# A change to a kernel

A Trainium2 kernel in raw Bass. Each change is traced through the code before it is run; then its result is given, and at the end why.

## The inputs

From the reference program:

~~~python
kernel_name = 'mk_sandwich_d2_jaxref_r8_29ce76'
~~~

The reference program's inputs, by name, type and shape:

~~~text
L0_attn_x: float32 [2, 2048, 128]
L0_attn_Wxproj: float32 [96, 128]
L0_attn_Wdt: float32 [1, 64]
L0_attn_bdt: float32 [1]
L0_attn_Wxs: float32 [16, 128]
L0_attn_A_log: float32 [1, 16]
L0_attn_Wout: float32 [128, 16]
L0_attn_Dp: float32 [128]
L0_ffn_Wg: float32 [8, 128]
L0_ffn_W1: float32 [8, 256, 128]
L0_ffn_W2: float32 [8, 128, 256]
L0_ffn_W3: float32 [8, 256, 128]
L1_attn_gamma: float32 [128]
L1_attn_w_q: float32 [128, 128]
L1_attn_w_kv: float32 [128, 256]
L1_attn_w_out: float32 [128, 128]
L1_ffn_Wg: float32 [8, 128, 512]
L1_ffn_Wu: float32 [8, 128, 512]
L1_ffn_Wd: float32 [8, 512, 128]
L1_ffn_Wr: float32 [128, 8]
~~~

## The kernel

This version passes the check below. Parts that the changes do not touch are left out, as marked.

~~~python
from contextlib import ExitStack
import numpy as np
import concourse.bass as bass
from concourse import mybir
from concourse.bass import ds
F32 = mybir.dt.float32
U32 = mybir.dt.uint32
I32 = mybir.dt.int32
BF16 = mybir.dt.bfloat16
ALU = mybir.AluOpType
ACT = mybir.ActivationFunctionType
AX = mybir.AxisListType
P = 128
NB, L, D = 2, 2048, 128
T = NB * L // P
TB = T // NB
CH = 4
J = TB // CH
W = J * P
NS = 16
E0, CAP, H0 = 8, NB * L // 8, 256
EPS = 1e-5
SEG = NB * L // 16
HD, DH = 8, 16
KW = 24
GR = NB * CH
HALF = DH // 2
VW = HD * (DH + 1)
PRODS = HD * P + HD * HALF
PW = PRODS + 1 + P
NF = 1 + P + HALF + DH
KF = NF + HALF
NKV = P + HD * KW
E1, H1 = 8, 512
NT = 2 * NB * L // P + E1 - 1
ROUNDS = 15
LEAD = 1
ROWS = D + E0
class Tally:
    def __init__(self, eng, sem):
        self.eng, self.sem, self.base, self.i, self.per, self.k = eng, sem, 0, 0, 0, 0
    def begin(self, i, per):
        self.i, self.per, self.k = i, per, 0
    def end(self, trips):
        assert self.k == self.per or trips == 1, (self.k, self.per)
        self.base += trips * self.k
        self.i, self.per, self.k = 0, 0, 0
    def mark(self, ins):
        ins.then_inc(self.sem, 1)
        self.k += 1
        return self.k
    def wait(self, k=None):
        self.eng.wait_ge(self.sem, LEAD + self.i * self.per + (self.base + (self.k if k is None else k)))
def program(nc, inp, outs):
    with ExitStack() as ctx:
        def sb(name, shape, dt=F32):
            return ctx.enter_context(nc.sbuf_tensor(name, shape, dt))
        leading = []
        def sem(name):
            leading.append(ctx.enter_context(nc.semaphore(name)))
            return leading[-1]
        def sw_sem(name):
            return ctx.enter_context(nc.semaphore(name))
        bank = [ctx.enter_context(nc.psum_tensor(f"bank{i}", [P, 512], F32)) for i in range(8)]
        x1row_dram = nc.dram_tensor("x1row_dram", [T * P, ROWS], F32, kind="Internal").ap()
        score_dram = nc.dram_tensor("score_dram", [E0, T * P], F32, kind="Internal").ap()
        list_dram = nc.dram_tensor("list_dram", [E0 * CAP], I32, kind="Internal").ap()
        sum_dram = nc.dram_tensor("sum_dram", [T * P, D], F32, kind="Internal").ap()
        x3row_dram = nc.dram_tensor("x3row_dram", [T * P, D], F32, kind="Internal").ap()
        y_dram = nc.dram_tensor("y_dram", [2 * T * P + NT * P, D], F32, kind="Internal").ap()
        CON = ("wa", "wxp", "wdt", "bdt", "alog", "wout", "dp", "ident", "wg0")
        LATER = ("blk", "tri", "bits", "low_bit", "iota", "pcol", "tile128", "emask", "wqkv", "gamma", "wo", "wr",
                 "mask_head", "twice", "tri128", "iota_t", "slot_pad", "choice128", "rev8")
        X = sb("X", [P, NB, CH, W])
# ... lines 75 to 78 left out
        def part(at, n, dt=F32):
            v = arena[:, at:at + n]
            return v if dt == F32 else v.bitcast(dt)
        arena2 = sb("arena2", [P, 2848])
        def small(at, n):
            return arena2[:, at:at + n]
# ... lines 85 to 93 left out
        st = sb("st", [P, NB, J, 6])
        mv = sb("mv", [P, NB, J, 2])
        ve = sb("ve", [P, NB, J])
        rstd = sb("rstd", [P, NB, J])
        nmr = sb("nmr", [P, NB, J])
        mvx = sb("mvx", [P, NB, J, 2])
        vex = sb("vex", [P, NB, J])
# ... lines 101 to 107 left out
        gate = sb("gate", [P, 1])
        yn = sb("yn", [P, NB, J, P])
        fin = xnf[:].rearrange("p u (c j d) -> p u c j d", c=2, j=J)
        row = sb("row", [P, NB, J, D])
# ... lines 112 to 151 left out
        xrT = part(3584, 2 * D).rearrange("p (u n) -> p u n", u=2)
        yr = part(3840, 4 * D).rearrange("p (u n) -> p u n", u=4)
        one_lo = part(0, T * P, BF16).rearrange("p (c t n) -> p c t n", c=2, t=T)
        one_hi = part(T * P, 3 * T * NT, BF16).rearrange("p (c k t n) -> p c k t n", c=2, k=3, t=T)
        iota_tb = part(T * P + 3 * T * NT, P // 2, BF16)
        slot_b = part(T * P + 3 * T * NT + P // 2, 2 * T, BF16).rearrange("p (k c t) -> p k c t", k=2, c=2)
        choice_b = part(T * P + 3 * T * NT + P // 2 + 2 * T, T, BF16).rearrange("p (c t) -> p c t", c=2)
        wqkv = sb("wqkv", [P, NKV + P])
        gamma = sb("gamma", [P, 1])
        wo = sb("wo", [P, P])
        wr = sb("wr", [P, E1])
        wgu = sb("wgu", [P, E1, 2 * H1])
        vx = small(0, J * VW).rearrange("p (k h e) -> p k h e", k=J, h=HD)
        kx = part(6144, J * HD * KF).rearrange("p (k h f) -> p k h f", k=J, h=HD)
        sums = part(6144 + J * HD * KF, NB * 2 * NF).rearrange("p (b g f) -> p b g f", b=NB, g=2)
        by_pair = part(6144 + J * HD * KF + NB * 2 * NF, NB * 2 * (HD * HALF + 1)).rearrange("p (b g n) -> p b g n", b=NB, g=2)
        by_one = part(6144 + J * HD * KF + NB * 2 * (NF + HD * HALF + 1), NB * 2 * P).rearrange("p (b g n) -> p b g n", b=NB,
                                                                                           g=2)
        zerob = sb("zerob", [P, 512], BF16)
        state = small(0, NB * (HD + 2) * VW).rearrange("p (b k n) -> p b k n", b=NB, k=HD + 2)
        mask_head = sb("mask_head", [P, 2, HD])
        shift1 = sb("shift1", [P, GR, J])
        twice = sb("twice", [P, 1])
        rden = small(NB * (HD + 2) * VW, 32).rearrange("p (k n) -> p k n", k=2)
        oT = sb("oT", [P, W])
        tri128 = sb("tri128", [P, P])
        iota_t = sb("iota_t", [P, P])
        slot_pad = sb("slot_pad", [P, NT])
        choice128 = sb("choice128", [P, 2, T])
        rev8 = sb("rev8", [P, E1])
        lg = part(13600, 256).rearrange("p (t e) -> p t e", t=T)
        oh = part(11264, 512).rearrange("p (c t e) -> p c t e", c=2, t=T)
        tmp = part(11776, 256).rearrange("p (t e) -> p t e", t=T)
        both = part(12032, 256).rearrange("p (e t) -> p e t", e=E1)
        scan = part(12288, 256).rearrange("p (e t) -> p e t", e=E1)
        off = sb("off", [P, 4, E1])
        offi = sb("offi", [P, E1], I32)
        top = sb("top", [P, 2, T])
        wts = sb("wts", [P, 2, T])
        slot = sb("slot", [P, 2, T])
        sloti = sb("sloti", [P, 2, 2, T], I32)
        ftile = sb("ftile", [1, NT, E1])
        ftf = sb("ftf", [1, NT])
# ... lines 195 to 325 left out
        s_later = sem("later_constants_loaded")
        s_fill = sem("constants_filled")
        s_dvech = sem("dve_chain")
        s_actch = sem("act_chain")
        s_wdt = sem("wdt_product")
        s_wa = sem("wa_ready")
        s_ea = sem("exp_alog")
        a_var = sem("a_var")
        a_rstd = sem("a_rstd")
        a_xnmr = sem("a_shift")
        a_xn = sem("a_xn")
        a_xt_ps = sem("a_xt_in_psum")
        a_xt = sem("a_xt")
        a_proj = sem("a_proj")
        a_lz = sem("a_softplus_parts")
        a_dt = sem("a_dt")
        a_bar = sem("a_bar")
        a_hc = sem("a_hc")
        a_y = sem("a_y")
        a_yvar = sem("a_y_var")
        a_yrstd = sem("a_y_rstd")
        a_ynmr = sem("a_y_shift")
        a_yn = sem("a_yn")
        a_x1var = sem("a_x1_var")
        a_x1rstd = sem("a_x1_rstd")
        a_x1n = sem("a_x1n")
        a_x1t_ps = sem("a_x1t_in_psum")
        a_x1t = sem("a_x1t")
        a_st_ps = sem("a_score_rows_in_psum")
        a_st = sem("a_score_rows")
        a_rowst = sem("a_rows_stored")
        a_scst = sem("a_scores_stored")
        s_out = sem("out_stored")
        def chunks(step):
            for c in range(-2, CH):
                step(c)
        def at_least(eng, signal, n):
            if n > 0:
                eng.wait_ge(signal, LEAD + n)
        def early(g, n):
            return isinstance(g.n, int) and g.n < n
        class Tile:
            def __init__(self, i, k):
                self.n, self.lap, self.ring, self.pair = 4 * i + k, i + k // 4, k % 4, k % 2
        def pipeline(eng, count, step, lead, lag, chain=None, per=0):
            def alone(s):
                if chain:
                    chain.begin(0, 0)
                step(lambda d: Tile(0, s + d) if 0 <= s + d < count else None)
                if chain:
                    chain.end(1)
# ... lines 377 to 388 left out
        QKV = (1, 2, 5, 6)
        TURNED = ((0, 1), (2, 5))
        QUARTERS = [(c, slice(h * T // 2, (h + 1) * T // 2)) for c in range(2) for h in range(2)]
        class Group:
            def __init__(self, i, k):
                self.n, self.b, self.trip = 2 * i + k, k % 2, i + k // 2
                self.place = CH * self.b + self.trip
        def groups(eng, step, lead, lag, first, chain=None, per=0):
            def alone(s):
                if chain:
                    chain.begin(0, 0)
                step(lambda d: Group(0, s + d) if 0 <= s + d < GR else None)
                if chain:
                    chain.end(1)
            last = first + (GR - lead - first) // 2 * 2
            for s in range(-lead, first):
                alone(s)
            with eng.Fori(0, (last - first) // 2) as i:
                if chain:
                    chain.begin(i, 2 * per)
                for k in range(first, first + 2):
                    step(lambda d: Group(i, k + d))
                if chain:
                    chain.end((last - first) // 2)
            for s in range(last, GR + lag):
                alone(s)
        block = ctx.enter_context(nc.Block())
# ... lines 416 to 418 left out
        sc_d = score_dram.rearrange("e (b c w) -> c e b w", b=NB, c=CH)
        Xv = X[:, :, :, :].rearrange("p b c (j d) -> p c b j d", j=J)
        @block.sync
        def _(sp):
# ... lines 423 to 426 left out
            for c in range(CH):
                for b in range(NB):
                    sp.dma_start(Xv[:, c, b], x_d[c, :, b]).then_inc(s_x[c], 16)
            for name in LATER:
                sp.dma_start(tiles[name][:], inp[name]).then_inc(s_later, 16)
# ... lines 432 to 453 left out
            def load_sums(at):
                g = at(0)
                if g:
                    if not early(g, 2):
                        sp.wait_ge(d_x2, LEAD + g.n - 1)
                    sp.dma_start(acc[:, g.b], sum_l[ds(g.place, 1)].rearrange("o p j d -> (o p) j d")).then_inc(d_acc[g.b], 16)
                    if early(g, 2) and g.b:
                        sp.dma_start(wd, inp["wd"]).then_inc(s_w1, 16)
            groups(sp, load_sums, 0, 0, 2)
            row3_d = x3row_dram.rearrange("(g j p) d -> g p j d", j=J, p=P)
            def store_rows(at):
                g = at(0)
                if g:
                    sp.wait_ge(q_row, LEAD + g.n + 1)
                    sp.dma_start(row3_d[ds(g.place, 1)].rearrange("o p j d -> (o p) j d"),
                                 row[:, g.b]).then_inc(q_rowst[g.b], 16)
            groups(sp, store_rows, 0, 0, 0)
# ... lines 471 to 475 left out
            def results(at):
                g, l = at(2), at(-1)
                if g:
                    if not early(g, 2):
                        sp.wait_ge(g_sum, LEAD + g.n - 1)
                    for c in range(2):
                        sp.dma_start(fin[:, g.b, c], y_l[ds(g.place, 1), :, c].rearrange("o p j d -> (o p) j d")).then_inc(
                            g_y[g.b], 16)
                if l:
                    sp.wait_ge(g_out, LEAD + l.n + 1)
                    sp.dma_start(out_l[ds(l.place, 1)].rearrange("o p j d -> (o p) j d"),
                                 x_l[:, ds(l.place, 1)].rearrange("p o j d -> p (o j) d")).then_inc(s_out, 16)
            groups(sp, results, 2, 1, 2)
            sp.wait_ge(s_out, LEAD + 16 * NB * CH)
        @block.gpsimd
        def _(pool):
# ... lines 492 to 498 left out
            def factors(c):
                for b in range(NB):
                    if c + 2 < CH:
                        pool.wait_ge(a_var, LEAD + (c + 2) * 2 + b + 1)
                        nc.gpsimd.tensor_tensor(rstdx[:, b], vex[:, b], mhalf[:, 0:J], ALU.pow).then_inc(a_rstd, 1)
                for var, done in ((a_yvar, a_yrstd), (a_x1var, a_x1rstd)):
                    for b in range(NB):
                        if c >= 0:
                            pool.wait_ge(var, LEAD + c * 2 + b + 1)
                            nc.gpsimd.tensor_tensor(rstd[:, b], ve[:, b], mhalf[:, 0:J], ALU.pow).then_inc(done, 1)
            chunks(factors)
            for t in range(T // 4):
# ... lines 511 to 514 left out
            def pool_gate(n):
                pc.wait()
                pc.mark(nc.gpsimd.tensor_tensor(pgate[:, n:n + 1], ones[:, 0:1], ones[:, 0:1], ALU.add))
# ... lines 518 to 543 left out
            def power(u, wait, n, done, count=J):
                pool.wait_ge(wait, LEAD + n)
                nc.gpsimd.tensor_tensor(rstd[:, u], ve[:, u], mhalf[:, 0:J], ALU.pow).then_inc(done, 1)
            def key_pass(at):
                g = at(1)
                if g:
                    if not early(g, 2):
                        pool.wait_ge(d_xn, LEAD + g.n - 1)
                    power(g.b, d_fvar, g.n + 1, d_frstd)
                    power(g.b, d_xvar, g.n + 1, d_xrstd)
            groups(pool, key_pass, 1, 0, 2)
            def query_pass(at):
                n, m, l, k = at(1), at(0), at(-1), at(-2)
                def query_pairs(a, j):
                    if a:
                        if not early(a, 1):
                            pool.wait_ge(q_trps, LEAD + 3 * (J * (a.n - 1) + (j + 1)))
                        t = J * a.place + j
                        q = q_all[:, ds(t, 1)].rearrange("p o n -> p (o n)")
                        nc.gpsimd.tensor_tensor(prod[:, j, HD * P:PRODS], q[:, 0:HD * HALF], q[:, HD * HALF:2 * HD * HALF],
                                                ALU.mult)
                        nc.gpsimd.tensor_copy(prod[:, j, PRODS + 1:], q[:, 0:P]).then_inc(q_pairs, 1)
# ... lines 566 to 571 left out
                if l:
                    if not early(l, 2):
                        pool.wait_ge(q_row, LEAD + l.n - 1)
                    power(l.b, q_yvar, l.n + 1, q_yrstd)
            pool.wait_ge(d_added, LEAD + J * GR)
            groups(pool, query_pass, 1, 3, 3)
            pool.wait_ge(r_lists, LEAD + 2)
            for u in range(2):
# ... lines 580 to 601 left out
            def last_factor(at):
                g = at(0)
                if g:
                    if not early(g, 2):
                        pool.wait_ge(g_yn, LEAD + g.n - 1)
                    power(g.b, g_var, g.n + 1, g_rstd)
            groups(pool, last_factor, 0, 0, 2)
        @block.scalar
        def _(act):
            ch = Tally(act, s_actch)
            tiles = dict(wa=wa, wxp=wxp, wdt=wdt, bdt=bdt, alog=negA, wout=wout, dp=dp, ident=ident, wg0=wg0)
            for name in CON:
                act.dma_start(tiles[name][:], inp[name]).then_inc(s_const, 16)
            act.wait_ge(s_alog, LEAD + 1)
            nc.scalar.activation(negA[:], negA[:], ACT.Exp).then_inc(s_ea, 1)
            act.wait_ge(s_fill, LEAD + 1)
            ch.begin(0, 0)
            def map_a(c):
                if 0 <= c + 1 < CH:
                    act.wait_ge(a_dt, LEAD + c + 2)
                    at_least(act, a_hc, c + 1)
                    nc.scalar.activation(abar[:], dz[:], ACT.Exp).then_inc(a_bar, 1)
                for b in range(NB):
                    if c >= 0:
                        act.wait_ge(a_ynmr, LEAD + c * 2 + b + 1)
                        for j in range(J):
                            last = nc.scalar.activation(yn[:, b, j], bank[3 + b][:, j * P:(j + 1) * P], ACT.Identity,
                                                        bias=nmr[:, b, j:j + 1], scale=rstd[:, b, j:j + 1])
                        last.then_inc(a_yn, 1)
                for b in range(NB):
                    if c + 2 < CH:
                        act.wait_ge(a_xnmr, LEAD + (c + 2) * 2 + b + 1)
                        at_least(act, a_xt_ps, (c + 1) * 2 + b + 1)
                        for j in range(J):
                            last = nc.scalar.activation(xn[:, b, j], Xv[:, c + 2, b, j], ACT.Identity,
                                                        bias=nmrx[:, b, j:j + 1], scale=rstdx[:, b, j:j + 1])
                        last.then_inc(a_xn, 1)
                for b in range(NB):
                    if c + 2 < CH:
                        act.wait_ge(a_xt_ps, LEAD + (c + 2) * 2 + b + 1)
                        at_least(act, a_y, (c + 1) * 2)
                        nc.scalar.activation(xnTA[:, c % 2, b], bank[b][:], ACT.Copy).then_inc(a_xt, 1)
                if c + 2 < CH:
                    act.wait_ge(a_proj, LEAD + c + 3)
                    at_least(act, a_dt, c + 2)
                    z = bank[2][0:32, :]
                    ch.mark(nc.scalar.activation(az[:], z, ACT.Abs, bias=bdt[:, 0:1]))
                    nc.scalar.activation(rz[:], z, ACT.Relu, bias=bdt[:, 0:1])
                    ch.wait()
                    ch.mark(nc.scalar.activation(ez[:], az[:], ACT.Exp, scale=-1.0))
                    ch.wait()
                    nc.scalar.activation(lz[:], ez[:], ACT.Ln, bias=ones[0:32, 0:1]).then_inc(a_lz, 1)
                for b in range(NB):
                    if c >= 0:
                        act.wait_ge(a_x1t_ps, LEAD + c * 2 + b + 1)
                        at_least(act, a_st_ps, c * 2)
                        nc.scalar.activation(x1T[:, b], bank[5 + b][:], ACT.Copy).then_inc(a_x1t, 1)
                for b in range(NB):
                    if c >= 0:
                        act.wait_ge(a_st_ps, LEAD + c * 2 + b + 1)
                        at_least(act, a_scst, 16 * c)
                        nc.scalar.activation(sT[:, b], bank[b][0:E0, :], ACT.Copy).then_inc(a_st, 1)
            chunks(map_a)
            ch.end(1)
            act.wait_ge(c_mxps, LEAD + 2)
            nc.scalar.activation(base[:, 2:3], bank[4][:, 0:1], ACT.Copy, scale=-1.0).then_inc(c_ex, 1)
            act.wait_ge(c_ex, LEAD + 1)
            nc.scalar.activation(hit[:], srch[:], ACT.Exp, bias=base[:, 2:3]).then_inc(c_ex, 1)
            for q in range(2):
                act.wait_ge(c_hot, LEAD + 2 * q + 1)
                half = slice(q * T // 2, (q + 1) * T // 2)
                nc.scalar.activation(valP[:, half].rearrange("p t e n -> p (t e n)"),
                                     oneB[:, half].rearrange("p t e n -> p (t e n)"), ACT.Copy,
                                     scale=pcol[:, 0:1]).then_inc(c_valp, 1)
            def move0(at):
                n, m, o = at(1), at(0), at(-1)
# ... lines 678 to 691 left out
            def normalise(out, src, b):
                for j in range(J):
                    last = nc.scalar.activation(out(j), src(j), ACT.Identity, bias=nmr[:, b, j:j + 1], scale=rstd[:, b, j:j + 1])
                return last
            def tokens(g):
                return lambda j: X[:].rearrange("p b c (j d) -> p (b c) j d", j=J)[:, ds(g.place, 1), j].rearrange(
                    "p o d -> p (o d)")
            def key_pass(at):
                g, m = at(1), at(0)
                def evict(j):
                    if m:
                        act.wait_ge(d_qkv, LEAD + J * m.n + (j + 1))
                        if not early(m, 1):
                            act.wait_ge(d_added, LEAD + J * (m.n - 1) + (j + 1))
                        qkv, kept = bank[QKV[j]], q_all[:, ds(J * m.place + j, 1)].rearrange("p o n -> p (o n)")
                        nc.scalar.activation(kx[:, j, :, 1 + P + HALF:], qkv[:, P:NKV].rearrange("p (h n) -> p h n", h=HD),
                                             ACT.Copy).then_inc(d_kv, 1)
                        nc.scalar.activation(vx[:, j, :, 1:], qkv[:, 0:P].rearrange("p (h e) -> p h e", h=HD), ACT.Copy)
                        nc.scalar.activation(kept[:, 0:P], qkv[:, NKV:NKV + P], ACT.Copy)
                        nc.scalar.activation(kept[:, P:], qkv[:, NKV:NKV + HD * HALF], ACT.Copy).then_inc(d_kv, 1)
# ... lines 712 to 715 left out
                if g:
# ... lines 717 to 723 left out
                    nc.scalar.activation(xnT[:, g.b], bank[0][:], ACT.Copy).then_inc(d_xt, 1)
            groups(act, key_pass, 1, 0, 2)
            def query_pass(at):
                m, l, k = at(0), at(-1), at(-2)
                def evict(j):
                    if m:
                        t = J * m.n + j
                        if not (early(m, 1) and j < 2):
                            act.wait_ge(q_num, LEAD + t - 1)
                        for h in range(2):
                            act.wait_ge(q_trps, LEAD + 3 * t + (h + 1))
                            nc.scalar.activation(prodT[:, j % 2, 512 * h:512 * (h + 1)], bank[h][:], ACT.Copy).then_inc(q_tr, 1)
                        act.wait_ge(q_trps, LEAD + 3 * t + 3)
                        nc.scalar.activation(prodT[0:HD * HALF + 1, j % 2, HD * P:HD * P + P],
                                             bank[2][0:HD * HALF + 1, P:2 * P], ACT.Copy)
                        nc.scalar.activation(prodT[:, j % 2, HD * P + P:], bank[2][:, 0:P], ACT.Copy).then_inc(q_tr, 1)
                evict(0)
                if k:
                    act.wait_ge(q_ynmr, LEAD + k.n + 1)
                    normalise(lambda j: yn[:, k.b, j], lambda j: bank[6][:, j * P:(j + 1) * P], k.b).then_inc(q_yn, 1)
                evict(1)
                if l:
# ... lines 746 to 757 left out
                if k:
                    act.wait_ge(q_rtps, LEAD + k.n + 1)
                    nc.scalar.activation(x1T[:, 0], bank[7][:], ACT.Copy).then_inc(q_rt, 1)
            groups(act, query_pass, 0, 2, 4)
            act.wait_ge(r_choices, LEAD + 2)
            nc.scalar.activation(top[:, 1], top[:, 1], ACT.Exp).then_inc(f_weights, 1)
            for q, (c, t) in enumerate(QUARTERS):
                act.wait_ge(r_one_hots, LEAD + 2 * q + 1)
                nc.scalar.activation(one_hi[:, c, 1, t].rearrange("p t n -> p (t n)"),
                                     one_hi[:, c, 0, t].rearrange("p t n -> p (t n)"), ACT.Copy,
                                     scale=pcol[:, 0:1]).then_inc(r_places, 1)
            def move(at):
                n, m, o = at(1), at(0), at(-1)
# ... lines 771 to 784 left out
            def finish(at):
                n, m = at(1), at(0)
                if n:
                    act.wait_ge(g_y[n.b], LEAD + 32 * n.trip + 32)
                    for j in range(J):
                        last = nc.scalar.activation(fin[:, n.b, 0, j], fin[:, n.b, 0, j], ACT.Copy,
                                                    scale=wts[:, 0, ds(J * n.place + j, 1)])
                    last.then_inc(g_first, 1)
                if m:
                    act.wait_ge(g_nmr, LEAD + m.n + 1)
                    normalise(lambda j: yn[:, m.b, j], lambda j: yn[:, m.b, j], m.b).then_inc(g_yn, 1)
            groups(act, finish, 1, 0, 2)
        @block.vector
        def _(dve):
            ch = Tally(dve, s_dvech)
            def stats(src, b, mean_var, out, ready):
                nc.vector.memset(gate[:], 0.0)
                for j in range(J):
                    last = nc.vector.bn_stats(st[:, b, j], src(j))
                ch.mark(last)
                ch.wait()
                nc.vector.memset(gate[:], 0.0)
                for j in range(J):
                    last = nc.vector.bn_aggr(mean_var[:, b, j], st[:, b, j])
                ch.mark(last)
                ch.wait()
                nc.vector.tensor_scalar(out[:, b], mean_var[:, b, :, 1], EPS, None, ALU.add).then_inc(ready, 1)
            ch.begin(0, 0)
            def first_stats(c):
                for b in range(NB):
                    dve.wait_ge(s_x[c], LEAD + 32)
                    at_least(dve, a_xn, (c - 1) * 2 + b + 1)
                    stats(lambda j: Xv[:, c, b, j], b, mvx, vex, a_var)
            dve.wait_ge(s_out, LEAD + 0)
            first_stats(0)
# ... lines 820 to 825 left out
            nc.vector.tensor_copy(wa[:, 0, 0:NS], bank[7][:, 0:NS])
            nc.vector.tensor_copy(wa[:, 1, NS:2 * NS], bank[7][:, 0:NS]).then_inc(s_wa, 1)
            PJ = bank[2]
            def vector_a(c):
                if -1 <= c < CH - 2:
                    first_stats(c + 2)
                if 0 <= c + 1 < CH:
                    dve.wait_ge(a_lz, LEAD + c + 2)
                    ch.mark(nc.vector.tensor_scalar(dz[:], ez[:], 1.0, 1.0, ALU.add, ALU.subtract))
                    ch.wait()
                    ch.mark(nc.vector.tensor_tensor(dz[:], ez[:], dz[:], ALU.subtract))
                    ch.wait()
                    ch.mark(nc.vector.tensor_tensor(dz[:], dz[:], lz[:], ALU.add))
                    ch.wait()
                    ch.mark(nc.vector.tensor_tensor(dtt[:], dz[:], rz[:], ALU.add))
                    ch.wait()
                    nc.vector.tensor_scalar(dz[:], dtt[:], negA[:, 0:1], -200.0, ALU.mult, ALU.max).then_inc(a_dt, 1)
                if c >= 0:
                    for b in range(NB):
                        dve.wait_ge(a_y, LEAD + c * 2 + b + 1)
                        stats(lambda j: bank[3 + b][:, j * P:(j + 1) * P], b, mv, ve, a_yvar)
                    for b in range(NB):
                        dve.wait_ge(a_yrstd, LEAD + c * 2 + b + 1)
                        nc.vector.scalar_tensor_tensor(nmr[:, b], mv[:, b, :, 0], -1.0, rstd[:, b], ALU.mult,
                                                       ALU.mult).then_inc(a_ynmr, 1)
                for b in range(NB):
                    if c + 2 < CH:
                        dve.wait_ge(a_rstd, LEAD + (c + 2) * 2 + b + 1)
                        at_least(dve, a_xn, (c + 1) * 2 + b + 1)
                        nc.vector.scalar_tensor_tensor(nmrx[:, b], mvx[:, b, :, 0], -1.0, rstdx[:, b], ALU.mult,
                                                       ALU.mult).then_inc(a_xnmr, 1)
                if 0 <= c + 1 < CH:
                    ch.mark(nc.vector.tensor_tensor(bx[:], dtt[:], PJ[32:64, :], ALU.mult))
                    ch.wait()
                    ch.mark(nc.vector.tensor_tensor(bx[:], bx[:], PJ[96:128, :], ALU.mult))
                    ch.wait()
                    dve.wait_ge(a_bar, LEAD + c + 2)
                    ch.mark(nc.vector.tensor_tensor_scan(hh[:], abar[:], bx[:], carry[:, 0:1], ALU.mult, ALU.add))
                    ch.wait()
                    nc.vector.tensor_copy(carry[:], hh[:, W - 1:W])
                    at_least(dve, a_y, (c + 1) * 2)
                    nc.vector.tensor_tensor(hc[:], hh[:], PJ[64:96, :], ALU.mult).then_inc(a_hc, 1)
                if c >= 0:
                    for b in range(NB):
                        dve.wait_ge(a_yn, LEAD + c * 2 + b + 1)
                        xc = Xv[:, c, b]
                        ch.mark(nc.vector.tensor_tensor(xc, xc, yn[:, b], ALU.add))
                        ch.wait()
                        stats(lambda j: Xv[:, c, b, j], b, mv, ve, a_x1var)
                    for b in range(NB):
                        dve.wait_ge(a_x1rstd, LEAD + c * 2 + b + 1)
                        at_least(dve, a_rowst, c * 32)
                        for j in range(J):
                            last = nc.vector.tensor_scalar(row[:, b, j], Xv[:, c, b, j], mv[:, b, j, 0:1],
                                                           rstd[:, b, j:j + 1], ALU.subtract, ALU.mult)
                        last.then_inc(a_x1n, 1)
            chunks(vector_a)
            ch.end(1)
            dve.wait_ge(s_later, LEAD + 16 * len(LATER))
            total = bank[7]
            def count(thr, out, junk):
                return nc.vector.tensor_scalar(junk[:], srch[:], thr.bitcast(F32), None, ALU.is_ge, ALU.add, accum_out=out)
            ch.begin(0, 3)
            ch.mark(nc.vector.memset(step[:], 0))
            ch.wait()
            dve.wait_ge(c_srch, LEAD + 16)
            count(step[:], cntb[:, 0:1], hit).then_inc(c_cnt, 1)
            dve.wait_ge(c_tot, LEAD + 1)
            ch.mark(nc.vector.tensor_scalar(step[:].bitcast(I32), total[:, 0:1], float(CAP), -1.0, ALU.is_lt, ALU.mult))
            ch.wait()
            ch.mark(nc.vector.tensor_tensor(cand[:, 0], bits[:, 0], step[:].to_broadcast([P, 4]), ALU.bitwise_xor))
            ch.wait()
            ch.end(1)
            def two_bits(r, at):
# ... lines 900 to 1030 left out
            def stats1(src, u, ready):
# ... lines 1032 to 1037 left out
                for j in range(J):
                    last = nc.vector.bn_aggr(mv[:, u, j], st[:, u, j])
                ch.mark(last)
                ch.wait()
                last = nc.vector.tensor_scalar(ve[:, u], mv[:, u, :, 1], EPS, None, ALU.add)
                if ready is not None:
                    last.then_inc(ready, 1)
# ... lines 1045 to 1047 left out
            def products(j, src, done):
                partitions = list(src.ap)[0]
                first = bass.AP(tensor=src.tensor, offset=src.offset, ap=[partitions, (1, HD), (0, HALF), (HD, DH)])
                second = bass.AP(tensor=src.tensor, offset=src.offset, ap=[partitions, (1, HD), (HD, HALF), (HD, DH)])
                nc.vector.tensor_tensor(prod[:, j, 0:HD * P].rearrange("p (h d i) -> p h d i", h=HD, d=HALF),
                                        first, second, ALU.mult).then_inc(done, 1)
            def shift(u, wait, n, done):
                dve.wait_ge(wait, LEAD + n)
                nc.vector.scalar_tensor_tensor(nmr[:, u], mv[:, u, :, 0], -1.0, rstd[:, u], ALU.mult,
                                               ALU.mult).then_inc(done, 1)
            xl = X[:].rearrange("p b c (j d) -> p (b c) j d", j=J)
# ... lines 1059 to 1064 left out
            def key_pass(at):
                g, m, l = at(1), at(0), at(-1)
                def key_products(a, j):
                    if a:
                        dve.wait_ge(d_kv, LEAD + 2 * (J * a.n + j) + 1)
                        if not early(a, 1):
                            dve.wait_ge(d_added, LEAD + J * (a.n - 1) + (j + 1))
                        k = kx[:, j, :, 1 + P + HALF:]
                        partitions = list(k.ap)[0]
                        first = bass.AP(tensor=k.tensor, offset=k.offset, ap=[partitions, (KF, HD), (0, HALF), (1, DH)])
                        second = bass.AP(tensor=k.tensor, offset=k.offset, ap=[partitions, (KF, HD), (1, HALF), (1, DH)])
                        nc.vector.tensor_tensor(kx[:, j, :, 1:1 + P].rearrange("p h (d i) -> p h d i", d=HALF), first, second,
                                                ALU.mult)
                        nc.vector.tensor_tensor(kx[:, j, :, 1 + P:1 + P + HALF], k[:, :, 0:HALF], k[:, :, HALF:DH],
                                                ALU.mult).then_inc(d_prod, 1)
                if g:
                    dve.wait_ge(d_acc[g.b], LEAD + 16 * g.trip + 16)
                    stats1(lambda j: acc[:, g.b, j], g.b, d_fvar)
                key_products(l, 3)
                if g:
                    dve.wait_ge(d_frstd, LEAD + g.n + 1)
                    nc.vector.scalar_tensor_tensor(shift1[:, ds(g.place, 1)].rearrange("p o j -> p (o j)"), mv[:, g.b, :, 0],
                                                   -1.0, rstd[:, g.b], ALU.mult, ALU.mult)
                    for j in range(J):
                        xc = xl[:, ds(g.place, 1), j].rearrange("p o d -> p (o d)")
                        last = nc.vector.scalar_tensor_tensor(xc, acc[:, g.b, j], rstd[:, g.b, j:j + 1], xc, ALU.mult, ALU.add)
                    last.then_inc(d_x2, 1)
                key_products(m, 0)
                if g:
                    dve.wait_ge(d_x2, LEAD + g.n + 1)
                    stats1(lambda j: xl[:, ds(g.place, 1), j].rearrange("p o d -> p (o d)"), g.b, None)
                    nc.vector.scalar_tensor_tensor(ve[:, g.b], ve[:, g.b], 1e-24 / D, mv[:, g.b, :, 1], ALU.mult,
                                                   ALU.max).then_inc(d_xvar, 1)
                key_products(m, 1)
                if g:
                    shift(g.b, d_xrstd, g.n + 1, d_xnmr)
                key_products(m, 2)
            groups(dve, key_pass, 1, 1, 2, ch, 5)
            dve.wait_ge(d_added, LEAD + J * GR)
            ch.begin(0, 0)
            nc.vector.memset(prod[:, :, PRODS:PRODS + 1], 1.0)
            nc.vector.memset(state[:, :, 0:HD], 0.0)
            for b in range(NB):
                ch.mark(nc.vector.tensor_copy(sums[:, b].rearrange("p g f -> p (g f)"), bank[3 + b][:, 0:2 * NF]))
                ch.wait()
                nc.vector.tensor_tensor(by_pair[:, b, :, 0:HD * HALF].rearrange("p g (f h) -> p g f h", h=HD),
                                        sums[:, b, :, 1 + P:1 + P + HALF].unsqueeze(3).to_broadcast([P, 2, HALF, HD]),
                                        mask_head[:].unsqueeze(2).to_broadcast([P, 2, HALF, HD]), ALU.mult)
                nc.vector.tensor_copy(by_pair[:, b, :, HD * HALF:], sums[:, b, :, 0:1])
                nc.vector.tensor_tensor(by_one[:, b].rearrange("p g (f h) -> p g f h", h=HD),
                                        sums[:, b, :, 1 + P + HALF:].unsqueeze(3).to_broadcast([P, 2, DH, HD]),
                                        mask_head[:].unsqueeze(2).to_broadcast([P, 2, DH, HD]), ALU.mult).then_inc(d_sums, 1)
            n = HD * HALF + 1
            for b in range(NB):
                dve.wait_ge(d_turned, LEAD + b + 1)
                def by_head(where, at_, rows=P):
                    return where[0:rows, at_:at_ + 2 * P].rearrange("p (h e) -> p h e", h=HD)[:, :, 0:DH + 1]
                own = bass.AP(tensor=state.tensor, offset=state[:, b].offset,
                              ap=[list(state.ap)[0], (VW + DH + 1, HD), (1, DH + 1)])
# ... lines 1124 to 1129 left out
            def query_pass(at):
                n, m, l, k, o = at(1), at(0), at(-1), at(-2), at(-3)
                def query_products(a, j):
                    if a:
                        if not early(a, 1):
                            dve.wait_ge(q_trps, LEAD + 3 * (J * (a.n - 1) + (j + 1)))
                        products(j, q_all[:, ds(J * a.place + j, 1)].rearrange("p o n -> p (o n)"), q_prod)
                def divide(g, half):
                    if g:
# ... lines 1139 to 1152 left out
                if k:
                    dve.wait_ge(q_yrstd, LEAD + k.n + 1)
                    ch.mark(nc.vector.scalar_tensor_tensor(nmr[:, k.b], mv[:, k.b, :, 0], -1.0, rstd[:, k.b], ALU.mult,
                                                           ALU.mult))
                    ch.wait()
                    nc.vector.tensor_tensor(nmr[:, k.b], nmr[:, k.b], shift1[:, ds(k.place, 1)].rearrange("p o j -> p (o j)"),
                                            ALU.add).then_inc(q_ynmr, 1)
                query_products(m, 3)
                if k:
                    dve.wait_ge(q_yn, LEAD + k.n + 1)
                    xc = xl[:, ds(k.place, 1)].rearrange("p o j d -> p (o j) d")
                    ch.mark(nc.vector.tensor_tensor(xc, xc, yn[:, k.b], ALU.add))
                    ch.wait()
                    stats1(lambda j: xl[:, ds(k.place, 1), j].rearrange("p o d -> p (o d)"), k.b, q_xvar)
                if o:
                    dve.wait_ge(q_lg, LEAD + o.n + 1)
                    nc.vector.tensor_copy(lg[:, ds(J * o.place, J)], bank[7][:, 0:J * E1].rearrange(
                        "p (j e) -> p j e", j=J)).then_inc(q_lgc, 1)
                query_products(n, 0)
# ... lines 1172 to 1175 left out
                if l:
# ... lines 1177 to 1179 left out
                    stats1(lambda j: bank[6][:, j * P:(j + 1) * P], l.b, q_yvar)
            groups(dve, query_pass, 1, 3, 3, ch, 10)
            dve.wait_ge(q_lgc, LEAD + NB * CH)
            ch.begin(0, 0)
            def do(ins):
                ch.mark(ins)
                ch.wait()
# ... lines 1187 to 1227 left out
            def across(v, n):
                return v.unsqueeze(2).to_broadcast([P, T // 2, n])
            def along(v):
                return v.unsqueeze(1).to_broadcast([P, T // 2, v.shape[-1]])
# ... lines 1232 to 1265 left out
            def finish(at):
                m, l = at(0), at(-1)
                if m:
# ... lines 1269 to 1272 left out
                    for j in range(J):
                        last = nc.vector.scalar_tensor_tensor(yn[:, m.b, j], fin[:, m.b, 1, j],
                                                              wts[:, 1, ds(J * m.place + j, 1)], fin[:, m.b, 0, j], ALU.mult,
                                                              ALU.add)
                    last.then_inc(g_sum, 1)
                    dve.wait_ge(g_sum, LEAD + m.n + 1)
                    stats1(lambda j: yn[:, m.b, j], m.b, g_var)
                if l:
                    dve.wait_ge(g_yn, LEAD + l.n + 1)
                    xc = xl[:, ds(l.place, 1)].rearrange("p o j d -> p (o j) d")
                    nc.vector.tensor_tensor(xc, xc, yn[:, l.b], ALU.add).then_inc(g_out, 1)
                if m:
                    shift(m.b, g_rstd, m.n + 1, g_nmr)
            groups(dve, finish, 0, 1, 2, ch, 2)
        @block.tensor
        def _(pe):
            for each in leading:
                pe.sem_inc(each, LEAD)
            pe.wait_ge(s_const, LEAD + 16 * len(CON))
            nc.tensor.matmul(bank[7][:, 0:NS], wxp[:], wdt[:], start=True, stop=True).then_inc(s_wdt, 1)
            pe.wait_ge(s_wa, LEAD + 1)
            def products_a(c):
                def outputs(b):
                    if 0 <= c + 1 < CH:
                        pe.wait_ge(a_hc, LEAD + c + 2)
                        at_least(pe, a_yn, (c + 1) * 2)
                        for j in range(J):
                            y = bank[3 + b][:, j * P:(j + 1) * P]
                            nc.tensor.matmul(y, xnTA[:, (c + 1) % 2, b, j * P:(j + 1) * P], diagD[:], start=True, stop=False)
                            last = nc.tensor.matmul(y, hc[:, j * P:(j + 1) * P], wout[:, b], start=False, stop=True)
                        last.then_inc(a_y, 1)
                for b in range(NB):
                    if c + 2 < CH:
                        pe.wait_ge(a_xn, LEAD + (c + 2) * 2 + b + 1)
                        at_least(pe, a_st, c * 2)
                        at_least(pe, a_xt, (c + 2) * 2)
                        for j in range(J):
                            last = nc.tensor.transpose(bank[b][:, j * P:(j + 1) * P], xn[:, b, j], ident[:])
                        last.then_inc(a_xt_ps, 1)
                if c + 2 < CH:
                    at_least(pe, a_hc, c + 2)
                    for b in range(NB):
                        pe.wait_ge(a_xt, LEAD + (c + 2) * 2 + b + 1)
                        last = nc.tensor.matmul(bank[2][:], wa[:, b], xnTA[:, c % 2, b], start=(b == 0), stop=(b == NB - 1))
                    last.then_inc(a_proj, 1)
                outputs(0)
                outputs(1)
                for b in range(NB):
                    if c >= 0:
                        pe.wait_ge(a_x1n, LEAD + c * 2 + b + 1)
                        at_least(pe, a_x1t, c * 2)
                        for j in range(J):
                            last = nc.tensor.transpose(bank[5 + b][:, j * P:(j + 1) * P], row[:, b, j], ident[:])
                        last.then_inc(a_x1t_ps, 1)
                for b in range(NB):
                    if c >= 0:
                        pe.wait_ge(a_x1t, LEAD + c * 2 + b + 1)
                        if c + 2 < CH:
                            pe.wait_ge(a_xt, LEAD + (c + 2) * 2 + b + 1)
                        at_least(pe, a_st, c * 2)
                        nc.tensor.matmul(bank[b][0:E0, :], wg0[:], x1T[:, b], start=True, stop=True).then_inc(a_st_ps, 1)
            chunks(products_a)
            pe.wait_ge(s_later, LEAD + 16 * len(LATER))
            def total(r, columns):
                pe.wait_ge(c_cnt, LEAD + r + 1)
                nc.tensor.matmul(bank[7][:, 0:columns], blk[:], cntb[:, 0:columns], start=True, stop=True).then_inc(c_tot, 1)
# ... lines 1339 to 1406 left out
            for b in range(NB):
                nc.tensor.matmul(bank[3 + b][:], zerob[:, 0:P], zerob[:], start=True, stop=False, skip_group_check=True)
            def key_pass(at):
                g, m, l = at(1), at(0), at(-1)
                def qkv(j):
                    if m:
                        if not early(m, 1):
                            pe.wait_ge(d_kv, LEAD + 2 * (J * (m.n - 1) + (j + 1)))
                        nc.tensor.matmul(bank[QKV[j]][:, 0:NKV + P], xnT[:, m.b, j * P:(j + 1) * P], wqkv[:], start=True,
                                         stop=True).then_inc(d_qkv, 1)
# ... lines 1417 to 1446 left out
            groups(pe, key_pass, 1, 1, 2)
            pe.wait_ge(d_xt, LEAD + GR)
            pe.wait_ge(d_kv, LEAD + 2 * J * GR)
            for b in range(NB):
                pe.wait_ge(d_sums, LEAD + b + 1)
# ... lines 1452 to 1576 left out
def kernel(**inputs):
# ... lines 1578 to 1588 left out
    def places(w):
        return w.reshape(D, HD, DH).transpose(0, 2, 1).reshape(D, -1)
# ... lines 1591 to 1633 left out
    for name, a in arrays.items():
        a = np.ascontiguousarray(a)
        feed[f"in_{name}"] = a
        inp[name] = nc.dram_tensor(f"in_{name}", a.shape, mybir.dt.from_np(a.dtype), kind="ExternalInput").ap()
    out = nc.dram_tensor("out_0", (T * P, D), F32, kind="ExternalOutput").ap()
# ... lines 1639 to 1642 left out
~~~

## The check

Each version is built for the chip and then run in the instruction-level simulator with its race detector on. The run must end, and the outputs must be finite and agree with the reference within bounds. A version can fail by a data race, a semaphore race, a deadlock, NaN or inf, wrong values, a read of memory that it has not written, or a refusal by the build. The simulator fills memory that was never written with NaN and refuses most reads of bytes that still belong to an earlier tile.

## Change 1, to the kernel above

~~~diff
--- before.py
+++ after.py
@@ -170,6 +170,7 @@
         zerob = sb("zerob", [P, 512], BF16)
         state = small(0, NB * (HD + 2) * VW).rearrange("p (b k n) -> p b k n", b=NB, k=HD + 2)
         mask_head = sb("mask_head", [P, 2, HD])
+        shift0 = sb("shift0", [P, GR, J])
         shift1 = sb("shift1", [P, GR, J])
         twice = sb("twice", [P, 1])
         rden = small(NB * (HD + 2) * VW, 32).rearrange("p (k n) -> p k n", k=2)
@@ -344,8 +345,7 @@
         a_y = sem("a_y")
         a_yvar = sem("a_y_var")
         a_yrstd = sem("a_y_rstd")
-        a_ynmr = sem("a_y_shift")
-        a_yn = sem("a_yn")
+        a_added = sem("a_x1")
         a_x1var = sem("a_x1_var")
         a_x1rstd = sem("a_x1_rstd")
         a_x1n = sem("a_x1n")
@@ -622,13 +622,6 @@
                     at_least(act, a_hc, c + 1)
                     nc.scalar.activation(abar[:], dz[:], ACT.Exp).then_inc(a_bar, 1)
                 for b in range(NB):
-                    if c >= 0:
-                        act.wait_ge(a_ynmr, LEAD + c * 2 + b + 1)
-                        for j in range(J):
-                            last = nc.scalar.activation(yn[:, b, j], bank[3 + b][:, j * P:(j + 1) * P], ACT.Identity,
-                                                        bias=nmr[:, b, j:j + 1], scale=rstd[:, b, j:j + 1])
-                        last.then_inc(a_yn, 1)
-                for b in range(NB):
                     if c + 2 < CH:
                         act.wait_ge(a_xnmr, LEAD + (c + 2) * 2 + b + 1)
                         at_least(act, a_xt_ps, (c + 1) * 2 + b + 1)
@@ -844,10 +837,6 @@
                     for b in range(NB):
                         dve.wait_ge(a_y, LEAD + c * 2 + b + 1)
                         stats(lambda j: bank[3 + b][:, j * P:(j + 1) * P], b, mv, ve, a_yvar)
-                    for b in range(NB):
-                        dve.wait_ge(a_yrstd, LEAD + c * 2 + b + 1)
-                        nc.vector.scalar_tensor_tensor(nmr[:, b], mv[:, b, :, 0], -1.0, rstd[:, b], ALU.mult,
-                                                       ALU.mult).then_inc(a_ynmr, 1)
                 for b in range(NB):
                     if c + 2 < CH:
                         dve.wait_ge(a_rstd, LEAD + (c + 2) * 2 + b + 1)
@@ -867,10 +856,14 @@
                     nc.vector.tensor_tensor(hc[:], hh[:], PJ[64:96, :], ALU.mult).then_inc(a_hc, 1)
                 if c >= 0:
                     for b in range(NB):
-                        dve.wait_ge(a_yn, LEAD + c * 2 + b + 1)
-                        xc = Xv[:, c, b]
-                        ch.mark(nc.vector.tensor_tensor(xc, xc, yn[:, b], ALU.add))
-                        ch.wait()
+                        dve.wait_ge(a_yrstd, LEAD + c * 2 + b + 1)
+                        for j in range(J):
+                            xc = Xv[:, c, b, j]
+                            last = nc.vector.scalar_tensor_tensor(xc, bank[3 + b][:, j * P:(j + 1) * P], rstd[:, b, j:j + 1], xc,
+                                                                  ALU.mult, ALU.add)
+                        last.then_inc(a_added, 1)
+                        nc.vector.scalar_tensor_tensor(shift0[:, CH * b + c], mv[:, b, :, 0], -1.0, rstd[:, b], ALU.mult, ALU.mult)
+                        dve.wait_ge(a_added, LEAD + c * 2 + b + 1)
                         stats(lambda j: Xv[:, c, b, j], b, mv, ve, a_x1var)
                     for b in range(NB):
                         dve.wait_ge(a_x1rstd, LEAD + c * 2 + b + 1)
@@ -1083,8 +1076,10 @@
                 key_products(l, 3)
                 if g:
                     dve.wait_ge(d_frstd, LEAD + g.n + 1)
-                    nc.vector.scalar_tensor_tensor(shift1[:, ds(g.place, 1)].rearrange("p o j -> p (o j)"), mv[:, g.b, :, 0],
-                                                   -1.0, rstd[:, g.b], ALU.mult, ALU.mult)
+                    ch.mark(nc.vector.scalar_tensor_tensor(nmr[:, g.b], mv[:, g.b, :, 0], -1.0, rstd[:, g.b], ALU.mult, ALU.mult))
+                    ch.wait()
+                    nc.vector.tensor_tensor(shift1[:, ds(g.place, 1)].rearrange("p o j -> p (o j)"), nmr[:, g.b],
+                                            shift0[:, ds(g.place, 1)].rearrange("p o j -> p (o j)"), ALU.add)
                     for j in range(J):
                         xc = xl[:, ds(g.place, 1), j].rearrange("p o d -> p (o d)")
                         last = nc.vector.scalar_tensor_tensor(xc, acc[:, g.b, j], rstd[:, g.b, j:j + 1], xc, ALU.mult, ALU.add)
@@ -1099,7 +1094,7 @@
                 if g:
                     shift(g.b, d_xrstd, g.n + 1, d_xnmr)
                 key_products(m, 2)
-            groups(dve, key_pass, 1, 1, 2, ch, 5)
+            groups(dve, key_pass, 1, 1, 2, ch, 6)
             dve.wait_ge(d_added, LEAD + J * GR)
             ch.begin(0, 0)
             nc.vector.memset(prod[:, :, PRODS:PRODS + 1], 1.0)
@@ -1295,7 +1290,7 @@
                 def outputs(b):
                     if 0 <= c + 1 < CH:
                         pe.wait_ge(a_hc, LEAD + c + 2)
-                        at_least(pe, a_yn, (c + 1) * 2)
+                        at_least(pe, a_added, (c + 1) * 2)
                         for j in range(J):
                             y = bank[3 + b][:, j * P:(j + 1) * P]
                             nc.tensor.matmul(y, xnTA[:, (c + 1) % 2, b, j * P:(j + 1) * P], diagD[:], start=True, stop=False)
~~~

### Trace

1. Hunks in order.
 - Allocation: adds `shift0`, [P, GR, J] F32 = 8*4*4 = 128 bytes per partition.
 - Semaphores: `a_ynmr` and `a_yn` go, `a_added` comes, through `sem(...)`.
 - `map_a` on ACT: the block writing `yn` from `bank[3 + b]` goes, with its waits on `a_ynmr`.
 - `vector_a`: the `nmr` product and its wait on `a_yrstd` go.
 - `vector_a` later: the add of `yn` becomes four `scalar_tensor_tensor` from `bank[3 + b]` into `Xv`, then a write of `shift0[:, CH * b + c]`, then a wait on `a_added`.
 - `key_pass` on DVE: `nmr` is written first, then `shift1 = nmr + shift0`; one new mark.
 - `groups(...)` for that pass: per goes 5 to 6.
 - PE `outputs`: the release of banks 3 and 4 is `a_added` rather than `a_yn`.

2. Algebra. Before: x1 = x + y*rstd - mean*rstd. After: X holds x + y*rstd, and -mean*rstd goes to `shift0`. This is constant along each token's D elements. The next readers are `stats(... Xv ..., a_x1var)` and `row = (Xv - mean) * rstd`, both unchanged by a per-token constant. In `key_pass`, `xc = acc * rstd + xc`, and the following stats are again blind to the constant. Does the constant come back? `query_pass` adds `shift1[:, ds(k.place, 1)]` into `nmr`, ACT uses it as bias in `yn`, and DVE adds `yn` to `xl` before `q_xvar` stats. With shift1 = nmr + shift0, both constants are restored there, once.

3. Index match. Write: b=0,c=0 gives 0; b=0,c=3 gives 3; b=1,c=0 gives 4; b=1,c=3 gives 7. Read: `self.place = CH * self.b + self.trip`, group n=0 gives 0, n=1 gives 4, n=6 gives 3, n=7 gives 7. `xl` folds "(b c)" the same way. All eight rows are written before the key pass.

4. Operand legality. The new instruction reads one PSUM tensor (`bank[3 + b]` slice, [P,128]), SBUF `xc`, and a [P,1] scalar `rstd[:, b, j:j+1]`, writing SBUF. The Trainium skill's PSUM page allows a VectorE instruction at most one tensor input from PSUM, and pointer scalars do not count. All starts are partition 0. Output and in1 coincide exactly, each element read then written at the same place. The `shift0` write takes [P,J] from `mv[:, b, :, 0]` and `rstd[:, b]`, equal shapes.

5. PSUM release. Chunk 0: PE at c=-1 has `at_least(pe, a_added, 0)`, no wait, and writes y of chunk 0. At c=0 it writes chunk 1 after `a_added` >= LEAD+2, reached when DVE has finished the j=3 read of bank 3 and of bank 4 for chunk 0. At c=2 it needs LEAD+6, chunks 0 to 2. The statistic reads precede those adds on DVE. Bank 4 is also used after the chunks (`bank[4][:, 0:1]`): PE first passes `a_x1n` up to LEAD+8, incremented after the last add, so no DVE read remains open.

6. Is X overwritten while ACT still reads it for `xn`? Previously `a_yn` ordered that. Now DVE waits on `a_yrstd`, which follows `a_yvar`, which follows `a_y` of the chunk. PE's y of chunk c came after its transposes of chunk c, which waited on `a_xn`. For chunk 0: `a_xn` 1,2 at c=-2, y at c=-1, add at c=0. The chain is complete.

7. Other waits lost with the ACT block. `xnTA` still waits on `a_y` (c+1)*2; `x1T` on `a_st_ps`; `sT` on `a_scst`; `ez`, `lz`, `rz` on `a_dt`; `abar` on `a_hc`. Each of these reuses is guarded by its own printed wait. `yn` is next written by ACT in `query_pass` before DVE reads it. The bodies of move0 and the first expert phase are partly left out and cannot be inspected for `yn` or `nmr`.

8. DVE neighbours in `vector_a`. RAW on X: `last.then_inc(a_added, 1)` on j=3, then `dve.wait_ge(a_added, LEAD + c*2 + b + 1)`: b=0,c=0 waits LEAD+1, b=1,c=3 waits LEAD+8, each matching its own increment. `shift0` reads `mv[:, b]` with no increment, and `stats` later overwrites `mv[:, b]`. Between them are `ch.mark(last)` on the fourth `bn_stats` and `ch.wait()`; the skill states that the VectorE queue is strict FIFO, so that later completion covers the earlier read. `mv[:, 1]` still holds y's statistics while b=0 is handled, since each b has its own slice. The last `shift0` write (b=1, c=3) is likewise followed by marked instructions and waits.

9. Could Pool overwrite `rstd[:, b]` while `shift0` reads it? Pool writes it for `a_x1rstd` after `a_x1var`, incremented by the final instruction of `stats`, past the waits of step 8. `ve[:, b]` is rewritten by DVE only after `a_yrstd` for that b, when Pool has read it. Neither slice is open to a collision.

10. Deadlock in the chunks. DVE at c does `a_hc` number c+2 before the add of chunk c. That needs `a_y` of chunk c, produced by PE at c-1, which needs `a_added` of chunk c-1, from DVE at c-1. PE at c-1 reaches `outputs` after the projection, needing `a_hc` c+1 and ACT's `a_xt`; ACT's `a_xt` at c-1 needs `a_y` of 2c, from PE at c-2. Every edge listed goes to an earlier step or stays within the same one, and none closes a cycle. Pool at c serves `a_var`, `a_yvar`, `a_x1var` in that order, and DVE issues them in that order. At c=3 no c+1 work exists, and only `a_yrstd` and `a_x1rstd` are awaited.

11. `key_pass` use of `nmr`. The new write comes earlier than `shift(...)`. Can ACT still be reading `nmr[:, g.b]` for group n-2? Pool has `pool.wait_ge(d_xn, LEAD + g.n - 1)` ahead of the power that gives `d_frstd`, and DVE waits for `d_frstd` n+1 before the write. For n=2 that is `d_xn` LEAD+1, group 0 finished. ACT's normalise there is in left-out lines, but `d_xn` was already the guard for `rstd` consumers. ACT for the present group should not take the intermediate value: its shift signal is `d_xnmr`, incremented by the final write. The tensor_tensor read of `nmr` comes after `ch.wait()`, and the second `nmr` write after the `d_x2` wait. `shift0` is read-only here.

12. Tally count. `finish` has one `stats1` and per 2. In `key_pass`, two calls give 4; the call with `None` is followed directly by a read of `ve`, and old per 5 implies one further mark in the left-out tail of `stats1`. The new explicit mark makes 6, and the loop of two groups makes 12 = 2*per. Phase A loses one mark per b and chunk, with `begin(0, 0)` and `end(1)` accepting any count. Consistent.

13. `a_added` receives LEAD from PE via `leading`, and otherwise only DVE increments it. Space grows by 128 bytes; the total cannot be formed from the printed lines.

14. Numerics. The unshifted X differs by a mean of order one times `rstd`, so fp32 rounding changes only at the last bits. Could that flip an expert selection near the threshold? It is possible in principle, but of the size of differences between any two fp32 evaluations.

15. Weighing. No printed line breaks an order, count or index. The riskiest new access is DVE reading banks 3 and 4 directly while PE refills them, closed by `at_least(pe, a_added, (c + 1) * 2)`; second is the early `nmr` write, closed by Pool's `d_xn` wait through `d_frstd`. The residue is left-out code and rounding in routing. The forecast is that the version should pass.

Verdict before the run: it passes the check (chance of passing: 88 in 100).

### Result

The version failed with a data race.

~~~text
RaceCondition: Single-core race (core 0)
WRITE(row) without proper synchronization with prior op READ(row) which is PE instruction #126, but this WRITE is only synchronized with PE instructions through #125.
Prior Instruction I-5835 :  PE Matmult wait:S[a_x1t]>=5 out=[dt.float32@bank5_set:[[512, 128], [1, 128]]] in=[dt.float32@ident_set:[[128, 128], [1, 128]], dt.float32@row_set:[[1024, 128], [1, 128]]] start_tensor_calc=True stop_tensor_calc=True is_transpose=True tile_size=(128, 128) tile_position=(0, 0) 
Current Instruction I-3400 : DVE TensorScalarPtr wait:S[a_rows_stored]>=97 out=[dt.float32@row_set:[[1024, 128], [1, 128]]] in=[dt.float32@X_set+1536:[[4096, 128], [1, 128]], dt.float32@mv_set:[[16, 128], [1, 1]], dt.float32@rstd_set:[[8, 128], [1, 1]]] op0=AluOpType.subtract reverse0=False op1=AluOpType.mult reverse1=False apply_transpose=False is_tensor_scalar_addr=False is_scalar_tensor_tensor=False is_tensor_tensor_scan=False negate_second_output=False 
~~~

## Trying a fix

The current DVE instruction writes `row` at offset 0 with `a_rows_stored` at 97 = LEAD + 32*3: chunk 3, b=0, j=0. The prior PE read, into bank 5 with `a_x1t` at 5 = LEAD + 2*2, is chunk 2's transpose of that slice. `a_rowst` covers only the store's read. The deleted `dve.wait_ge(a_yn, ...)` ordered the transpose: ACT's `yn` of chunk 3 followed its copy into `x1T` of chunk 2, which waits on `a_x1t_ps`. For chunks 1 and 2 `a_bar` still carries that order, but at c=3 its block is skipped. The repair needs chunk c-1's transpose of each b finished before `row[:, b]` is rewritten. `a_x1t_ps` counts exactly that, as (c - 1) * 2 + b + 1; waiting beside `a_rowst` covers both b.

~~~diff
--- before.py
+++ after.py
@@ -869,4 +869,5 @@
                         dve.wait_ge(a_x1rstd, LEAD + c * 2 + b + 1)
                         at_least(dve, a_rowst, c * 32)
+                        at_least(dve, a_x1t_ps, (c - 1) * 2 + b + 1)
                         for j in range(J):
                             last = nc.vector.tensor_scalar(row[:, b, j], Xv[:, c, b, j], mv[:, b, j, 0:1],
~~~

At c=3 the waits become LEAD+5 and LEAD+6, reached at the last transposes of chunk 2 for each b. At c=0 the counts are -1 and 0, so `at_least` emits nothing. PE reaches those transposes from DVE's chunk c-1 signals, so no cycle appears, and PE alone raises `a_x1t_ps` after LEAD. No tally or space changes. The remaining risk is another order that `a_yn` carried into left-out code, or rounding in expert selection. Chance of passing: 86 in 100.

The patched version passed the check.

The run confirms that the added wait closes the race and that nothing else in the change fails the check; the patched version was not run on a chip. It cures the fault and undoes no line of the change. At chunks 1 and 2 the order already held through `a_bar`, so the wait adds order only at chunk 3, where DVE can no longer rewrite `row` ahead of PE's transposes. No other printed place shows the same slip.

## Why change 1 failed

A buffer may be rewritten only after every read of its old contents has finished; across engines a signal, or a chain of signals, has to carry that order. Before the change that chain for `row` ran from PE through ACT to DVE, so `a_yn` protected a buffer that ACT does not touch in `map_a`. On a chip the order is missing too: the Trainium skill's architecture overview calls unsynchronised access to the same memory a real hazard, so wrong values are possible if PE lags.

The trace in hindsight. Step 7 stopped short. It asked only whether ACT's own buffers (`xnTA`, `x1T`, `sT`, `lz`, `abar`) kept a guard, not what DVE had learned through `a_yn` about earlier ACT waits. No step visited the reuse of `row`, although step 6 traced just such an indirect route for `xn`. Listing the readers of `row` in the chunks gives the store that `a_rowst` counts, whose lines are left out, and PE's `nc.tensor.transpose(bank[5 + b][:, j * P:(j + 1) * P], row[:, b, j], ident[:])`. No printed DVE line in the failing version waits on the signal of the second; the patched version adds that wait.

Step 10 looked at c=3 but said that "only `a_yrstd` and `a_x1rstd` are awaited". Of DVE that is false: `a_y`, `a_added` and `a_rowst` are awaited too. It used the point to close a deadlock and never asked which orderings vanish with the c+1 work. Step 15's "No printed line breaks an order, count or index" fell with it.

To carry over. When a change removes an engine's signal to another, list every buffer the waiting engine later reads or overwrites and check that each earlier conflicting access by any other engine or DMA is still ordered, directly or through other signals. Repeat this for the last trip, where guarded waits such as `a_bar` drop out.
